# A change to a kernel

A Trainium2 kernel in raw Bass. Each change is traced through the code before it is run; then its result is given, and at the end why.

## The inputs

From the reference program:

~~~python
kernel_name = 'mk_conv_preact_d4_conv_nchw256_r4_29c0bb'
~~~

The reference program's inputs, by name, type and shape:

~~~text
x: float32 [16, 64, 16, 16]
L0_conv_od1_ca: float32 [16, 64]
L0_conv_od1_fs: float32 [64, 16]
L0_conv_od1_fc: float32 [64, 16]
L0_conv_od1_ff: float32 [64, 16]
L0_conv_od1_fw: float32 [64, 16]
L0_conv_od1_sp: float32 [1, 64, 3, 3]
L0_conv_od1_W: float32 [64, 64]
L0_conv_bn1_g: float32 [64]
L0_conv_bn1_b: float32 [64]
L0_conv_bn1_m: float32 [64]
L0_conv_bn1_v: float32 [64]
L0_conv_od2_ca: float32 [16, 64]
L0_conv_od2_fs: float32 [64, 16]
L0_conv_od2_fc: float32 [64, 16]
L0_conv_od2_ff: float32 [128, 16]
L0_conv_od2_fw: float32 [128, 16]
L0_conv_od2_sp: float32 [1, 64, 3, 3]
L0_conv_od2_W: float32 [128, 64]
L0_conv_bn2_g: float32 [128]
L0_conv_bn2_b: float32 [128]
L0_conv_bn2_m: float32 [128]
L0_conv_bn2_v: float32 [128]
L0_conv_proj_w: float32 [64, 128]
L0_conv_bn3_g: float32 [64]
L0_conv_bn3_b: float32 [64]
L0_conv_bn3_m: float32 [64]
L0_conv_bn3_v: float32 [64]
L0_conv_ca_w1: float32 [4, 64]
L0_conv_ca_w2: float32 [64, 4]
L0_conv_sa_w: float32 [1, 2, 7, 7]
L1_conv_Wk: float32 [64, 64]
L1_conv_bk: float32 [64]
L1_conv_Wq: float32 [64, 64]
L1_conv_bq: float32 [64]
L1_conv_Wv: float32 [64, 64]
L1_conv_bv: float32 [64]
L1_conv_Wr: float32 [64, 64]
L1_conv_br: float32 [64]
L1_conv_w_dw: float32 [64, 2]
L2_conv_W3: float32 [64, 64, 3, 3]
L2_conv_W1: float32 [64, 64]
L2_conv_b: float32 [64, 8]
L3_conv_w_qk: float32 [128, 64]
L3_conv_qk_g: float32 [128]
L3_conv_qk_b: float32 [128]
L3_conv_qk_m: float32 [128]
L3_conv_qk_v: float32 [128]
L3_conv_w_v: float32 [64, 64]
L3_conv_v_g: float32 [64]
L3_conv_v_b: float32 [64]
L3_conv_v_m: float32 [64]
L3_conv_v_v: float32 [64]
L3_conv_w_pe: float32 [64, 1, 5, 5]
L3_conv_pe_g: float32 [64]
L3_conv_pe_b: float32 [64]
L3_conv_pe_m: float32 [64]
L3_conv_pe_v: float32 [64]
L3_conv_w_proj: float32 [64, 64]
L3_conv_pr_g: float32 [64]
L3_conv_pr_b: float32 [64]
L3_conv_pr_m: float32 [64]
L3_conv_pr_v: float32 [64]
~~~

## The kernel

This version passes the check below. Parts that the changes do not touch are left out, as marked.

~~~python
from contextlib import ExitStack
import numpy as np
import concourse.bass as bass
from concourse import mybir
P = 128
C = 64
NB = 16
NP = NB // 2
W = 16
HW = W * W
CH = NP // 2
NG = NP // 2
# ... lines 13 to 15 left out
HD = C // HEADS
AREA = 4
AP_ = HW // AREA
# ... lines 19 to 25 stand in the diff
CONST = [("pairavg", 128), ("pairavg_by_out", 128), ("to_by_out", 128), ("ident", 128), ("own", 128), ("apart", 128), ("fold", 64), ("lap1", 2 * HW),
         ("lap2", 2 * HW), ("headmask", 4), ("spread", NG * 128), ("spsel", 3 * 128), ("eye4", 32)]
WEIGHT = [("ca1", 32), ("gates1", 4 * 128), ("sp1", 18), ("W1", 128),
# ... lines 29 to 33 left out
          ("qW", 128), ("kW", 128), ("vW", 128), ("pW", 128)]
BN1, BN2, BN3, BNQ, BNK, BNV, BNPE, BNPR = range(8)
PE_HALF = 8
NBN = 10
PARAM = [("g", NBN), ("b", NBN), ("m", NBN), ("v", NBN), ("bk", 1), ("br", 1), ("w0", 1), ("hb", 8), ("pe", 25), ("pe4", 10)]
def places(table):
    at, out = 0, {}
# ... lines 41 to 46 left out
HG = 4
STEPS_MORE = 13
DVE_TAPS = [(dy, dx) for dy in range(PE_ROWS, 5) for dx in range(5)]
# ... lines 50 to 52 left out
CHAIN = ([("norm", 0)] + [(n, 0) for n in ("ctx", "gate", "taps", "conv", "spread")] + [("y1",)]
         + [(n, 1) for n in ("ctx", "gate", "taps", "conv", "spread")]
         + [("y2", 0), ("y3", 0), ("y2", 1), ("y3", 1), ("mlp1",), ("mlp2",), ("h4T", 0), ("h4T", 1), ("conv7",),
            ("add", 0), ("add", 1)]
         + [("norm", 1), ("in1", 0), ("in1", 1), ("pyramid",), ("levels", 0), ("levels", 1), ("levels_T", 0),
            ("levels_T", 1), ("scores1", 0), ("scores1", 1), ("mix", 0), ("mix", 1), ("out1", 0), ("out1", 1)]
         + [("norm", 2), ("het", 0), ("het", 1)])
LAG = 3
SCHEDULE = []
for n in range(len(CHAIN) + LAG):
    if n < len(CHAIN):
        SCHEDULE.append((*CHAIN[n], 0))
    if n == CHAIN.index(("ctx", 1)):
        SCHEDULE.append(("later_weights",))
    if n >= LAG:
# ... lines 68 to 74 stand in the diff
    def __getitem__(self, at):
        t = at[self.axis]
        g = (t.start if isinstance(t, slice) else t) // NG
        local = slice(t.start - NG * g, t.stop - NG * g) if isinstance(t, slice) else t - NG * g
        return self.groups[g][at[:self.axis] + (local,) + at[self.axis + 1:]]
def program(nc, x_in, const_in, weight_in, param_in, out):
# ... lines 81 to 89 left out
    with ExitStack() as ctx:
# ... lines 91 to 94 left out
        psum = ctx.enter_context(nc.psum_tensor("psum", [P, 8 * 512], F32))
        def bank(n, a=0, b=512):
            return psum[:, n * 512 + a:n * 512 + b]
        X = sb("X", NP * HW).rearrange("p (t n) -> p t n", t=NP)
# ... lines 99 to 102 left out
        def cst(name):
            return const[:, const_at[name][0]:const_at[name][1]]
# ... lines 105 to 108 left out
        ident = cst("ident")
        K7 = wt("K7").rearrange("p (k c n) -> p k c n", k=NK, c=2)
        lap = [None, cst("lap1").rearrange("p (k n) -> p k n", k=NK), cst("lap2").rearrange("p (k n) -> p k n", k=NK)]
        hetW = wt("hetW").rearrange("p (q x o) -> p q x o", q=2, x=3)
        xn_pad = sb("xn_pad", NP * 324).rearrange("p (t y x) -> p t y x", t=NP, y=18)
        v_pad = sb("v_pad", NP * 400).rearrange("p (t y x) -> p t y x", t=NP, y=20)
        w4 = sb("w4", 2 * 5 * 32).rearrange("p (h x o) -> p h x o", h=2, x=5)
        small_bytes = [0]
        small = sb("small", 1200)
        def sm(cols):
            small_bytes[0] += cols
            assert small_bytes[0] <= 1200
            return small[:, small_bytes[0] - cols:small_bytes[0]]
        bn_s, bn_t, bn_ve = sm(NBN), sm(NBN), sm(NBN)
        half_neg = sm(NBN)
        w0br, hb_sum = sm(1), sm(1)
        stats = [sm(NP * 6).rearrange("p (t s) -> p t s", t=NP) for _ in range(4)]
        mv = [sm(NP * 2).rearrange("p (t s) -> p t s", t=NP) for _ in range(4)]
        gn_d, gn_d2, gn_ve, gn_rs, gn_nb = ([sm(NP) for _ in range(4)] for _ in range(5))
        xmean = sm(NP)
        ctx1, ctx2 = sm(NP), sm(NP)
        gate1, gate2, afw1, sa1, afw2, sa2 = (sm(n * NP).rearrange("p (k t) -> p k t", k=n) for n in (4, 6, 1, 1, 2, 2))
        hsum1, hsum3 = sm(NP), sm(NP)
        pooled, mlp_r = (sm(2 * NP).rearrange("p (s t) -> p s t", s=2) for _ in range(2))
        mlp_s, cag = sm(NP), sm(NP)
        sT = sm(2 * NK * NB).rearrange("p (c k i) -> p c k i", c=2, k=NK)
        kmax, kbias, ksum, krec = sm(NP), sm(NP), sm(NP), sm(NP)
# ... lines 136 to 141 stand in the diff
        orec = sb("orec", NT * HEADS).rearrange("p (t g h) -> p t g h", t=NP, g=4)
        AREA_COLS = 33300
        region = sb("region", AREA_COLS)
        used = [0]
        def take(cols):
            used[0] += cols
            assert used[0] <= AREA_COLS, used[0]
            return region[:, used[0] - cols:used[0]]
        def pairs(cols=HW, layout="p (t n) -> p t n", axis=1, **sizes):
# ... lines 151 to 153 left out
            return ByGroup([region[:, at:at + n].rearrange(layout, t=NG, **sizes)
# ... lines 155 to 165 left out
        taps_x = [[region[:, at:at + W * 18].rearrange("p (y x) -> p y x", y=W)
                   for at in (used[0] + W * 18 * i, AREA_COLS // 2 + used[0] + W * 18 * i)] for i in range(2)]
        used[0] += 2 * W * 18
# ... lines 169 to 187 left out
        xn3 = take(NP * HW).rearrange("p (t n) -> p t n", t=NP)
        q3, k3 = (take(2 * 512).rearrange("p (s t m) -> p s t m", s=2, t=8) for _ in range(2))
        km = take(2 * 4 * 512).rearrange("p (s t h m) -> p s t h m", s=2, t=8, h=HG)
# ... lines 191 to 194 left out
        e3T = take(NE * 512).rearrange("p (r n) -> p r n", r=NE)
        ob = take(2 * 256).rearrange("p (s a c) -> p s a c", s=2, a=2)
        acc, opp, yout = (xn_pad.rearrange("p t y x -> p (t y x)")[:, a * HW:b * HW].rearrange("p (s n) -> p s n", n=HW)
# ... lines 198 to 204 stand in the diff
        pairavg_loaded, const_loaded, param_loaded, w_early, w_late = (
            sem(n) for n in ("pairavg_loaded", "const_loaded", "param_loaded", "w_early", "w_late"))
        stored = [sem(f"stored{r}") for r in range(4)]
        v4_ready = [sem(f"v4_ready{r}") for r in range(2)]
        rows_ready = [sem(f"rows_ready{g}") for g in range(2)]
        names = ("half_ready pad_ready bn_ve_ready bn_pow_ready bias_ready bn_ready row_ready zero_ready zero3_ready diag_ready pe4_ready "
                 "xmean_ready y1_mm h1_ready y2_mm h2_ready y3_mm h3_ready max_ready mean_ready mlp1_mm mlp1_ready "
                 "mlp2_mm cag_tanh cag_ready h4_ready h4T_mm sT_part sT_ready conv7_mm map3_ready map3_mm  "
                 "k_mm  kbias_ready ek_ready ekT_mm ekT_ready xT_mm xT_ready vT_mm vT_ready qT_mm ql_ready "
# ... lines 214 to 220 stand in the diff
        (half_ready, pad_ready, bn_ve_ready, bn_pow_ready, bias_ready, bn_ready, row_ready, zero_ready, zero3_ready, diag_ready, pe4_ready,
         xmean_ready, y1_mm, h1_ready, y2_mm, h2_ready, y3_mm, h3_ready, max_ready, mean_ready, mlp1_mm, mlp1_ready,
         mlp2_mm, cag_tanh, cag_ready, h4_ready, h4T_mm, sT_part, sT_ready, conv7_mm, map3_ready, map3_mm,
         k_mm, kbias_ready, ek_ready, ekT_mm, ekT_ready, xT_mm, xT_ready, vT_mm, vT_ready, qT_mm, ql_ready,
# ... lines 225 to 231 stand in the diff
            [sem(f"{n}{i + 1}") for i in range(2)] for n in (
                "ctx_mm", "ctx_ready", "gate_mm", "gate_tanh", "gate_ready", "dyn_ready", "taps_mm", "taps_ready", "map_mm", "map_ready",
                "xs_ready"))
        lbias_ready, el_ready, elT_mm, elT_ready = ([sem(f"{n}_{g}") for g in range(2)] for n in (
            "lbias_ready", "el_ready", "elT_mm", "elT_ready"))
# ... lines 237 to 242 stand in the diff
        where = {}
        def claim(pe, key, sem_of_reader, value, kind="bulk"):
            n = ring[kind][claimed[kind] % len(ring[kind])]
            claimed[kind] += 1
            if n in reader:
                pe.wait_ge(*reader[n])
            reader[n] = (sem_of_reader, value)
            where[key] = n
            return n
        block = ctx.enter_context(nc.Block())
# ... lines 253 to 263 stand in the diff
            def context(i, g):
                _, _, ctx_src, ca, _, _ = conv_in[i]
                if i == 0:
# ... lines 267 to 270 left out
                n = claim(pe, ("ctx", i, g), ctx_ready[i], g + 1, "small")
                mm(bank(n, 0, NG)[0:32, :], wt(ca), ctx_src[:, NG * g:NG * (g + 1)], start=True, stop=True)\
                    .then_inc(ctx_mm[i], 1)
            def gates(i, g):
                _, ctx_, _, _, gates_w, n_gates = conv_in[i]
                pe.wait_ge(ctx_ready[i], g + 1)
                n = claim(pe, ("gate", i, g), gate_tanh[i], g + 1, "small")
# ... lines 278 to 281 left out
            def tap_sums(i, g):
# ... lines 283 to 285 left out
                pe.wait_ge(*((xn_ready[g], NG), (h1_ready, NG * (g + 1)))[i])
                n = claim(pe, ("taps", i, g), taps_ready[i], g + 1)
                for dy in range(3):
                    for tt in range(NG):
                        last = mm(bank(n, 0, HW)[32 * tt:32 * tt + 32, :], wsps[i][:, NG * g + tt, dy, :],
# ... lines 291 to 293 left out
            def shift_taps(i, g):
# ... lines 295 to 298 left out
                for dx in range(3):
                    for tt in range(NG):
                        rows = slice(32 * tt, 32 * tt + 32)
# ... lines 302 to 313 left out
            def y1(g):
# ... lines 315 to 321 left out
            def y2(jj, g):
# ... lines 323 to 329 left out
            def y3(jj, g):
# ... lines 331 to 371 left out
            def in1(jj, g):
                j = 2 * g + jj
                ts = (2 * j, 2 * j + 1)
                pe.wait_ge(xn_ready[g], 1 * NG + 2 * jj + 2)
# ... lines 376 to 384 left out
                for key, w, mm_sem, ready in (("qT", "Wq", qT_mm, ql_ready), ("vT", "Wv", vT_mm, vT_ready)):
# ... lines 386 to 457 left out
            def out_product(t):
                pe.wait_ge(mix_ready, t + 1)
                pe.wait_ge(q_ready, t // 2 + 1)
                n = claim(pe, ("y1out", t), x_ready[1], t + 1)
# ... lines 462 to 477 left out
                for t in (4 * g + 2 * jj, 4 * g + 2 * jj + 1):
                    context_out(t)
# ... lines 480 to 504 stand in the diff
                pe.wait_ge(v3_ready, t // 2 + 1)
                pe.wait_ge(twice_ready, 2 * (t + 1))
                n = claim(pe, ("va", t), va_ready, 2 * t + 2, kind)
# ... lines 508 to 510 left out
                last.then_inc(va_mm, 1)
            def block3_pos(j, dx):
                if dx == 0:
                    pe.wait_ge(v4_ready[j % 2], 16 * 16 * (j // 2 + 1))
                    claim(pe, ("pe", j), acc_start, 2 * j + 2, "pos")
                n = where[("pe", j)]
                for c in range(4):
                    last = mm(bank(n)[32 * c:32 * c + 32, :], w4[:, c % 2, dx, :],
                              v4[:, j % 2, c, :, :, dx:dx + W], start=(dx == 0), stop=(dx == 4),
                              tile_position=(0, 32 * c))
                if dx == 4:
                    last.then_inc(pe_mm, 1)
            def scores3(t):
                j = t // 2
                if t % 2 == 0:
                    pe.wait_ge(q3_ready, j + 1)
                    pe.wait_ge(km_ready, HG * (j + 1))
                banks = [claim(pe, ("s", 4 * t + r), ssub_ready, 4 * t + r + 1, "S") for r in range(4)]
                for a2 in range(2):
                    for c in range(2):
                        a = 4 * (t % 2) + 2 * a2 + c
                        for r in range(4):
                            rows = slice(32 * r, 32 * r + 32)
# ... lines 534 to 544 left out
            def values3(w):
# ... lines 546 to 548 left out
                if r == 0:
                    pe.wait_ge(va_ready, 2 * t + 2)
                    claim(pe, ("o", t), ob_ready, t + 1, "o")
                dst = bank(where[("o", t)])[:, 0:AREA * 72].rearrange("p (a b h e) -> p a b h e", a=2, b=2, h=HEADS)
                for a2 in range(2):
                    for hp in range(2):
                        h = 4 * hh + 2 * hp
                        at = (2 * a2 + hp) * 128
                        for c in range(2):
                            half = slice(64 * c, 64 * c + 64)
# ... lines 559 to 563 left out
            def back3(t):
                pe.wait_ge(ob_ready, t + 1)
                n = claim(pe, ("oT", t), opp_ready, t + 1, "M")
                for a2 in range(2):
                    last = tr(bank(n, a2 * 128, a2 * 128 + 128), ob[:, t % 2, a2, :], ident)
                last.then_inc(oT_mm, 1)
            def out3(t):
                pe.wait_ge(opp_ready, t + 1)
# ... lines 572 to 579 stand in the diff
                     "levels": levels1, "levels_T": levels_T, "scores1": scores1, "mix": mix1, "out1": out1, "het": het,
                     "start3": start3}
            for name, *at in SCHEDULE:
                if name in steps:
                    steps[name](*at)
            scores3(0)
            pe.wait_ge(diag_ready, 3)
            for w in range(NT + STEPS_MORE):
                t, r = divmod(w, 4)
                j, r8 = divmod(w, 8)
                if r == 0 and 1 <= t < NP:
# ... lines 591 to 595 left out
                if r == 1 and 0 <= t - 3 < NP:
                    back3(t - 3)
                if r == 3 and 0 <= t - 3 < NP:
                    out3(t - 3)
                if j + 1 < CH and r8 in (0, 2, 4):
                    block3_in(j + 1, "vkq"[r8 // 2])
                if w == 0:
                    block3_v(0, "M")
                if r8 == 6 and j + 1 < CH:
                    block3_v(2 * (j + 1), "M")
                if w == 1 or (r8 == 2 and 1 <= j < CH):
# ... lines 607 to 614 stand in the diff
            small_n = [0]
            stats_at = {}
            def step(ins):
# ... lines 618 to 633 left out
            def gn_variance(l, g):
                dve.wait_ge(gn_avg[g], l + 1)
                dve.wait_ge(gn_mv[g], NG * (l + 1))
                n = where[("gn", l, g)]
                avg = bank(n, 0, 8).rearrange("p (t s) -> p t s", t=4)
                c = slice(4 * g, 4 * g + 4)
                step(v.tensor_tensor(gn_d[l][:, c], mv[l][:, c, 0], avg[:, :, 0], ALU.subtract))
                step(v.tensor_tensor(gn_d2[l][:, c], gn_d[l][:, c], gn_d[l][:, c], ALU.mult))
                v.scalar_tensor_tensor(out=gn_ve[l][:, c], in0=gn_d2[l][:, c], scalar=GN_EPS, in1=avg[:, :, 1],
                                       op0=ALU.add, op1=ALU.add).then_inc(gn_var[g], 1)
            def gn_coefs(l, g):
# ... lines 645 to 648 left out
                v.scalar_tensor_tensor(out=gn_nb[l][:, c], in0=avg[:, :, 0], scalar=-1.0, in1=gn_rs[l][:, c],
                                       op0=ALU.mult, op1=ALU.mult).then_inc(gn_coef[g], 1)
            def gn_apply(l, t, dst):
                dve.wait_ge(gn_coef[t // NG], l + 1)
# ... lines 653 to 655 left out
                v.tensor_scalar(dst, src, gn_rs[l][:, t:t + 1], gn_nb[l][:, t:t + 1], ALU.mult, ALU.add)\
                    .then_inc(xn_ready[t // NG], 1)
            dve.wait_ge(param_loaded, 16)
            v.tensor_scalar(bn_ve, par("v"), 1e-5, None, ALU.add).then_inc(bn_ve_ready, 1)
# ... lines 660 to 664 left out
            def norm(l, g):
                if l == 0:
# ... lines 667 to 672 left out
                    v.tensor_tensor(xmean[:, c], gn_d[0][:, c], gn_rs[0][:, c], ALU.mult).then_inc(xmean_ready, 1)
# ... lines 674 to 680 left out
                else:
                    dve.wait_ge(y1out_mm, NP)
                    later_norm(3, g, lambda t: xn3[:, t, :])
            def context(i, g):
                dve.wait_ge(ctx_mm[i], g + 1)
                v.tensor_scalar((ctx1, ctx2)[i][0:32, NG * g:NG * (g + 1)], bank(where[("ctx", i, g)], 0, NG)[0:32, :],
                                (1.0, 1.0 / HW)[i], 0.0, ALU.mult, ALU.max).then_inc(ctx_ready[i], 1)
            def gates(i, g):
                if i == 0 and g == 0:
# ... lines 690 to 692 left out
                    v.tensor_tensor(bn_t, par("b"), bn_t, ALU.subtract).then_inc(bn_ready, 1)
                    dve.wait_ge(bn_ready, 1)
                gate = (gate1, gate2)[i]
                c = slice(NG * g, NG * (g + 1))
                dve.wait_ge(gate_tanh[i], g + 1)
                v.tensor_scalar(gate[:, :, c], gate[:, :, c], 0.5, 0.5, ALU.mult, ALU.add).then_inc(gate_ready[i], 1)
                dve.wait_ge(gate_ready[i], g + 1)
                v.tensor_tensor(wsps[i][:, c, :, 0:6],
                                wt(("sp1", "sp2")[i]).rearrange("p (y o) -> p y o", y=3).unsqueeze(1).broadcast_to([P, NG, 3, 6]),
                                gate[:, 0, c].unsqueeze(2).unsqueeze(3).broadcast_to([P, NG, 3, 6]), ALU.mult)\
                    .then_inc(dyn_ready[i], 1)
                v.tensor_tensor((wd1, wd2)[i][:, c, :], wt(("W1", "W2")[i]).unsqueeze(1).broadcast_to([P, NG, 128]),
                                gate[:, 1, c].unsqueeze(2).broadcast_to([P, NG, 128]), ALU.mult)\
# ... lines 706 to 708 left out
                step(v.tensor_tensor(afw[:, :, c], gate[:, 2:2 + m, c], gate[:, 2 + m:2 + 2 * m, c], ALU.mult))
                bn = (BN1, BN2)[i]
                v.tensor_scalar(sa[:, :, c], afw[:, :, c], bn_s[:, bn:bn + 1], 0.5, ALU.mult, ALU.mult)\
                    .then_inc(dyn_ready[i], 1)
            def map_input(i, g):
                xsrc, xdst = ((xn0, xs0), (h1, hs1))[i]
                for j in (2 * g, 2 * g + 1):
                    c = slice(2 * j, 2 * j + 2)
                    dve.wait_ge(map_ready[i], 2 * j + 2)
                    dve.wait_ge(*((xn_ready[g], 2 * (j % 2) + 2), (h1_ready, 2 * j + 2))[i])
                    v.scalar_tensor_tensor(out=xdst[:, c, :], in0=sp_map[i][:, c, :], scalar=1.0,
                                           in1=xsrc[:, c, W:W + HW], op0=ALU.add, op1=ALU.mult).then_inc(xs_ready[i], 1)
            def later_weights():
# ... lines 722 to 727 stand in the diff
                j = 2 * g + jj
                dve.wait_ge(h3_ready, 2 * j + 2)
                v.tensor_reduce(pooled[:, 1, 2 * j:2 * j + 2], h3[:, 2 * j:2 * j + 2, :], X_AXIS, ALU.max)\
                    .then_inc(max_ready, 1)
            def channel_mlp1(g):
                c = slice(NG * g, NG * (g + 1))
                dve.wait_ge(h3_ready, NG * (g + 1))
                v.tensor_scalar(pooled[:, 0, c], hsum3[:, c], 1.0 / HW, None, ALU.mult).then_inc(mean_ready, 1)
# ... lines 736 to 739 left out
                v.tensor_tensor(mlp_s[0:8, c], mlp_r[0:8, 0, c], mlp_r[0:8, 1, c], ALU.add).then_inc(mlp1_ready, 1)
            def tokens4(jj, g):
                j = 2 * g + jj
                if jj == 0:
                    own = cag[:, NG * g:NG * (g + 1)]
                    dve.wait_ge(cag_tanh, g + 1)
                    v.tensor_scalar(own, own, 0.5, 0.5, ALU.mult, ALU.add).then_inc(cag_ready, 1)
                dve.wait_ge(cag_ready, g + 1)
                for t in (2 * j, 2 * j + 1):
                    v.tensor_scalar(h4[:, t, :], h3[:, t, :], cag[:, t:t + 1], None, ALU.mult).then_inc(h4_ready, 1)
                dve.wait_ge(h4T_mm, j + 1)
                src = bank(where[("h4T", j)]).rearrange("p (q k b c) -> p q k b c", q=2, k=NK, b=2)
                for ch, op in ((0, ALU.add), (1, ALU.max)):
# ... lines 753 to 756 left out
            def mean4(g):
                dve.wait_ge(sT_part, 4 * (g + 1))
                own_images = sT[:, 0, :, GB * g:GB * (g + 1)]
                v.tensor_scalar(own_images, own_images, 1.0 / C, None, ALU.mult).then_inc(sT_ready, 1)
            def add0(jj, g):
# ... lines 762 to 767 left out
                v.scalar_tensor_tensor(out=X[:, c, :].rearrange("p t n -> p (t n)"),
                                       in0=x_add[:, c, :].rearrange("p t n -> p (t n)"), scalar=0.5,
                                       in1=X[:, c, :].rearrange("p t n -> p (t n)"), op0=ALU.mult, op1=ALU.add)\
                    .then_inc(x_ready[0], 1)
# ... lines 772 to 775 left out
            def keys_max(j):
# ... lines 777 to 780 left out
                v.tensor_scalar(kbias[:, c], kmax[:, c], -1.0, par("bk"), ALU.mult, ALU.add).then_inc(kbias_ready, 1)
            def level_max(j, s):
                c = slice(2 * j, 2 * j + 2)
                if s == 0:
                    src = xn1[:, c, :]
                    dve.wait_ge(xn_ready[j // 2], 1 * NG + 2 * (j % 2) + 2)
# ... lines 787 to 791 left out
                v.tensor_scalar(lbias[s][:, c], lmax[s][:, c], -1.0, None, ALU.mult).then_inc(lbias_ready[j // 2], 1)
            def tokens(j):
                c = slice(2 * j, 2 * j + 2)
                for key, mm_sem, dst, row, ready in (("qT", qT_mm, qT, "bq_row", ql_ready), ("vT", vT_mm, vT, "bv_row", vT_ready)):
                    dve.wait_ge(mm_sem, j + 1)
                    v.tensor_tensor(dst[:, c, :, :].rearrange("p t k c -> p (t k) c"),
                                    bank(where[(key, j)]).rearrange("p (t c) -> p t c", t=4),
                                    wt(row).unsqueeze(1).broadcast_to([P, 4, 128]), ALU.add).then_inc(ready, 1)
# ... lines 800 to 814 left out
            def scores_in(t):
                dve.wait_ge(a_mm, t + 1)
                n = where[("a", t)]
                v.tensor_tensor(att[:, t, :, :], bank(n, 0, 384).rearrange("p (s c) -> p s c", s=3),
                                cst("apart").unsqueeze(1).broadcast_to([P, 3, 128]), ALU.add).then_inc(amask_ready, 1)
                v.tensor_tensor(ctxT[:, t, :], bank(n, 384, 512), cst("own"), ALU.mult).then_inc(ctxT_ready, 1)
# ... lines 821 to 824 left out
                v.scalar_tensor_tensor(out=abias[:, t, :], in0=amax[:, t, :], scalar=-1.0, in1=lrec[:, t, :],
                                       op0=ALU.mult, op1=ALU.mult).then_inc(arec_ready, 1)
            def mixing(j):
                c = slice(2 * j, 2 * j + 2)
                ts = (2 * j, 2 * j + 1)
# ... lines 830 to 846 left out
                for t in ts:
                    dve.wait_ge(cw_mm, t + 1)
                    dve.wait_ge(dve_small, at[t])
                    v.scalar_tensor_tensor(out=mix2[:, t, 0:128], in0=bank(where[("cw", t)], 0, 128),
                                           scalar=krec[:, t:t + 1], in1=mix[:, t, 0:128],
                                           op0=ALU.mult, op1=ALU.add).then_inc(mix_ready, 1)
            def add_out1(t):
                dve.wait_ge(y1out_mm, t + 1)
                v.scalar_tensor_tensor(out=X[:, t, :], in0=bank(where[("y1out", t)], 0, HW), scalar=w0br,
                                       in1=X[:, t, :], op0=ALU.add, op1=ALU.add).then_inc(x_ready[1], 1)
                gn_stats(2, t, x_ready[1], t + 1)
# ... lines 858 to 873 left out
            def out1(jj, g):
# ... lines 875 to 879 left out
            def het(jj, g):
                j = 2 * g + jj
                for t in (2 * j, 2 * j + 1):
# ... lines 883 to 888 stand in the diff
                    dve.wait_ge(zero3_ready, 7)
                src = bank(where[("va", t)]).rearrange("p (a g h d) -> p a g h d", a=AREA, g=8, h=2)
                for hh in range(2):
                    half = slice(64 * hh, 64 * hh + 64)
                    dst = va[half, 4 * t:4 * t + 4, :, :, :].rearrange("p t b (g h) e -> p t (b g) h e", h=2)
                    v.tensor_copy(dst[:, :, :, hh, 0:8], src[half, :, :, hh, :]).then_inc(va_ready, 1)
            def tap(t, i):
                dy, dx = DVE_TAPS[i]
                win = v_pad[:, t, dy:dy + W, dx:dx + W]
                a = acc[:, t % 4, :].rearrange("p (y x) -> p y x", y=W)
                if i == 0:
                    dve.wait_ge(pe_mm, t // 2 + 1)
                    q = t % 2
                    prev = bank(where[("pe", t // 2)], q * HW, (q + 1) * HW).rearrange("p (y x) -> p y x", y=W)
                    done_sem = acc_start
                else:
                    if i == 1:
                        dve.wait_ge(acc_start, t + 1)
                    else:
                        dve.wait_ge(acc_step, (ND - 1) * 2 * (t // 2) + 2 * (i - 2) + t % 2 + 1)
                    prev, done_sem = a, acc_step
                v.scalar_tensor_tensor(out=a, in0=win, scalar=pe_w[:, 5 * PE_ROWS + i:5 * PE_ROWS + i + 1], in1=prev,
                                       op0=ALU.mult, op1=ALU.add).then_inc(done_sem, 1)
# ... lines 912 to 923 left out
            def normalise(t):
# ... lines 925 to 930 left out
                v.tensor_tensor(ob[:, t % 2, :, :].rearrange("p a (b h d) -> p (a b) h d", b=2, h=HEADS), src[:, :, :, 0:8],
                                orec[:, t, :, :].unsqueeze(3).broadcast_to([P, 4, HEADS, HD]), ALU.mult)\
                    .then_inc(ob_ready, 1)
            def add_pos(t):
                dve.wait_ge(oT_mm, t + 1)
                dve.wait_ge(acc_step, (ND - 1) * 2 * (t // 2 + 1) - 1 + t % 2)
                if t >= 2:
                    dve.wait_ge(y3out_mm, t - 1)
                v.scalar_tensor_tensor(out=opp[:, t % 2, :], in0=bank(where[("oT", t)], 0, HW), scalar=bn_t[:, BNPE:BNPE + 1],
                                       in1=acc[:, t % 4, :], op0=ALU.add, op1=ALU.add).then_inc(opp_ready, 1)
            def add_out3(t):
# ... lines 942 to 945 left out
                v.scalar_tensor_tensor(out=yout[:, t % 4, :], in0=bank(where[("y3out", t)], 0, HW),
                                       scalar=bn_s[:, BNPR:BNPR + 1], in1=X[:, t, :], op0=ALU.mult, op1=ALU.add)\
                    .then_inc(yout_ready, 1)
# ... lines 949 to 955 stand in the diff
            dve.wait_ge(diag_ready, 3)
            for w in range(NT + STEPS_MORE):
                t, r = divmod(w, 4)
                j, r8 = divmod(w, 8)
                if r == 0 and 0 <= t - 2 < NP:
                    normalise(t - 2)
                if r == 0 and 0 <= t - 4 < NP:
                    add_out3(t - 4)
                if r == 2 and 0 <= t - 3 < NP:
# ... lines 965 to 973 left out
                if w in (1, 2):
                    values_in(w - 1)
                if r8 == 7 and j + 1 < CH:
# ... lines 977 to 983 stand in the diff
            a = nc.scalar
            def gates(i, g):
                act.wait_ge(gate_mm[i], g + 1)
                n_gates = (4, 6)[i]
                a.activation((gate1, gate2)[i][:, :, NG * g:NG * (g + 1)],
                             bank(where[("gate", i, g)], 0, n_gates * NG).rearrange("p (k t) -> p k t", k=n_gates),
                             ACT.Tanh, scale=0.5).then_inc(gate_tanh[i], 1)
            def taps_out(i, g):
                act.wait_ge(taps_mm[i], g + 1)
                a.activation(taps_x[i][g][:, :, 1:1 + W], bank(where[("taps", i, g)], 0, HW).rearrange("p (y x) -> p y x", y=W),
                             ACT.Copy).then_inc(taps_ready[i], 1)
            def input_gate(i, g):
                for t in range(NG * g, NG * (g + 1)):
                    act.wait_ge(map_mm[i], t + 1)
                    a.activation(sp_map[i][:, t, :], bank(where[("map", i, t)], 0, HW), ACT.Tanh,
                                 scale=0.5).then_inc(map_ready[i], 1)
            def silu1(g):
                act.wait_ge(dyn_ready[0], 3 * (g + 1))
                for t in range(NG * g, NG * (g + 1)):
                    act.wait_ge(y1_mm, t // 2 + 1)
                    q = t % 2
                    a.activation(h1[:, t, W:W + HW], bank(where[("y1", t // 2)], q * HW, (q + 1) * HW), ACT.Silu,
                                 scale=sa1[:, 0, t:t + 1], bias=bn_t[:, BN1:BN1 + 1], accum_out=hsum1[:, t:t + 1])\
                        .then_inc(h1_ready, 1)
            def silu2(jj, g):
                act.wait_ge(dyn_ready[1], 3 * (g + 1))
                for t in (4 * g + 2 * jj, 4 * g + 2 * jj + 1):
                    for b in range(2):
                        act.wait_ge(y2_mm, 2 * t + b + 1)
                        a.activation(h2[:, t, b, :], bank(where[("y2", t, b)], 0, HW), ACT.Silu,
                                     scale=sa2[:, b, t:t + 1], bias=bn_t[:, BN2:BN2 + 1]).then_inc(h2_ready, 1)
            def silu3(jj, g):
                for t in (4 * g + 2 * jj, 4 * g + 2 * jj + 1):
                    act.wait_ge(y3_mm, t + 1)
                    a.activation(h3[:, t, :], bank(where[("y3", t)], 0, HW), ACT.Silu, scale=bn_s[:, BN3:BN3 + 1],
                                 bias=bn_t[:, BN3:BN3 + 1], accum_out=hsum3[:, t:t + 1]).then_inc(h3_ready, 1)
            def het_out(jj, g):
                j = 2 * g + jj
                act.wait_ge(bias_ready, 2)
                act.wait_ge(het_mm, j + 1)
                for q in range(2):
                    a.activation(X[:, 2 * j + q, :], bank(where[("het", j)], q * HW, (q + 1) * HW), ACT.Identity, bias=hb_sum)\
                        .then_inc(x_ready[2], 1)
# ... lines 1027 to 1034 left out
            def exp_keys(j):
                act.wait_ge(kbias_ready, j + 1)
                for q in range(2):
                    t = 2 * j + q
                    a.activation(ek[:, t, :], bank(where[("k", j)], q * HW, (q + 1) * HW), ACT.Exp,
                                 bias=kbias[:, t:t + 1], accum_out=ksum[:, t:t + 1]).then_inc(ek_ready, 1)
            def copy_T(key, mm_sem, step, j, dst, ready):
                act.wait_ge(mm_sem, step + 1)
                a.activation(dst[:, :, 2 * j:2 * j + 2, :].rearrange("p k t c -> p t k c"),
                             bank(where[(*key, step)]).rearrange("p (t k c) -> p t k c", t=2, k=NK), ACT.Copy)\
                    .then_inc(ready, 1)
# ... lines 1046 to 1072 left out
            def channel_softmax(t):
                act.wait_ge(arec_ready, t + 1)
                for s in range(3):
                    last = a.activation(att[:, t, s, :], att[:, t, s, :], ACT.Exp, scale=lrec[:, t, s:s + 1],
                                        bias=abias[:, t, s:s + 1], accum_out=asum[:, t, s:s + 1])
# ... lines 1078 to 1101 left out
            def block3_q(j):
                act.wait_ge(q3_mm, j + 1)
                if j >= 2:
                    act.wait_ge(s_mm, 8 * (j - 1))
                a.activation(q3[:, j % 2, :, :].rearrange("p t m -> p (t m)"), bank(where[("q3", j)]), ACT.Identity,
                             scale=bn_s[:, BNQ:BNQ + 1], bias=bn_t[:, BNQ:BNQ + 1]).then_inc(q3_ready, 1)
            def block3_k(j):
                act.wait_ge(k3_mm, j + 1)
                a.activation(k3[:, j % 2, :, :].rearrange("p t m -> p (t m)"), bank(where[("k3", j)]), ACT.Identity,
                             scale=bn_s[:, BNK:BNK + 1], bias=bn_t[:, BNK:BNK + 1]).then_inc(k3_ready, 1)
            def block3_v(j):
                act.wait_ge(v3_mm, j + 1)
                a.activation(v_pad[:, 2 * j:2 * j + 2, 2:18, 2:18],
# ... lines 1115 to 1121 stand in the diff
                             ACT.Copy, scale=cst("headmask")[:, h:h + 1]).then_inc(km_ready, 1)
            def exp3(u):
                act.wait_ge(ssub_ready, u + 1)
                if u >= NE:
                    act.wait_ge(e3T_mm, u - NE + 1)
                a.activation(e3[:, u % NE, :], s_sub[:, u % NE, :], ACT.Exp, scale=HD ** -0.5).then_inc(e3_ready, 1)
            def probs_out(u):
                act.wait_ge(e3T_mm, u + 1)
                if u >= NE:
                    act.wait_ge(o_mm, u - NE + 1)
# ... lines 1132 to 1142 stand in the diff
                if name in steps:
                    steps[name](*at)
            for w in range(NT + 2):
                j, r8 = divmod(w, 8)
                if w >= 2:
# ... lines 1148 to 1153 stand in the diff
                    if r8 == 2:
                        block3_k(j + 1)
                    if r8 == 4:
                        block3_q(j + 1)
                    for h in {3: (0,), 4: (1,), 5: (2,), 6: (3,)}.get(r8, ()):
                        masked_keys(j + 1, h)
        @block.gpsimd
        def _(pool):
            g_ = nc.gpsimd
            g_.memset(half_neg, -0.5).then_inc(half_ready, 1)
            def zero_pads(i):
                for g in range(2):
                    ts = slice(NG * g, NG * (g + 1))
                    rows = (xn0, h1)[i][:, ts, :].rearrange("p t (y x) -> p t y x", x=W)
                    g_.memset(rows[:, :, 0:W + 2:W + 1, :], 0.0).then_inc(pad_ready, 1)
                    g_.memset(wsps[i][:, ts, :, 6:32], 0.0).then_inc(pad_ready, 1)
                    g_.memset(taps_x[i][g][:, :, 0:W + 2:W + 1], 0.0).then_inc(pad_ready, 1)
            def zero_borders():
                g_.memset(xn_pad[:, :, 0:18:17, :], 0.0).then_inc(zero_ready, 1)
                g_.memset(xn_pad[:, :, 1:17, 0:18:17], 0.0).then_inc(zero_ready, 1)
# ... lines 1174 to 1176 left out
            def gn_power(l, g):
                pool.wait_ge(gn_var[g], l + 1)
                c = slice(4 * g, 4 * g + 4)
# ... lines 1180 to 1189 left out
            g_.tensor_scalar(pe_w, par("pe"), bn_s[:, BNPE:BNPE + 1], None, ALU.mult).then_inc(diag_ready, 1)
            pool.wait_ge(diag_ready, 1)
            pool.wait_ge(const_loaded, 16)
            for h in range(2):
                c = slice(5 * h, 5 * h + 5)
                g_.tensor_scalar(pe4_w[:, c], par("pe4")[:, c], bn_s[:, PE_HALF + h:PE_HALF + h + 1], None, ALU.mult)\
                    .then_inc(pe4_ready, 1)
                pool.wait_ge(pe4_ready, h + 1)
                g_.tensor_tensor(w4[:, h, :, :], cst("eye4").unsqueeze(1).broadcast_to([P, 5, 32]),
                                 pe4_w[:, c].unsqueeze(2).broadcast_to([P, 5, 32]), ALU.mult).then_inc(diag_ready, 1)
# ... lines 1200 to 1206 stand in the diff
                pool.wait_ge(zero3_ready, 5 + hh)
                half = slice(64 * hh, 64 * hh + 64)
                ones = va[half, :, :, :, :].rearrange("p t b (g h) e -> p (t b g) h e", h=2)
                g_.memset(ones[:, :, hh, 8], 1.0).then_inc(zero3_ready, 1)
            pool.wait_ge(zero3_ready, 7)
            def shifted_input(t):
                pool.wait_ge(xn_ready[t // NG], 3 * NG + t % NG + 1)
                g_.tensor_scalar(X[:, t, :], X[:, t, :], bn_t[:, BNPR:BNPR + 1], None, ALU.add).then_inc(xt_ready, 1)
            def values_twice(j):
                pool.wait_ge(v3_ready, j + 1)
                if j:
                    pool.wait_ge(va_mm, 2 * j)
                for t in (2 * j, 2 * j + 1):
                    at = 4 * (t % 2)
                    for r in range(2):
                        g_.tensor_copy(v_twice[:, at:at + 4, r, :].rearrange("p t (y x) -> p t y x", y=4),
                                       v_pad[:, t, 2:18, 2:18].rearrange("p (t y) x -> p t y x", t=4))\
                            .then_inc(twice_ready, 1)
            values_twice(0)
            gn_power(3, 1)
            for t in range(NP):
# ... lines 1228 to 1232 left out
        def _(sp):
            def load_x(j):
                sp.dma_start(X[:, 2 * j:2 * j + 2, :], x_dram[:, 2 * j:2 * j + 2, :]).then_inc(x_loaded[j], 16)
            load_x(0)
            sp.dma_start(param, param_in).then_inc(param_loaded, 16)
            load_x(1)
            head = const_at["pairavg"][1]
            sp.dma_start(const[:, 0:head], const_in[:, 0:head]).then_inc(pairavg_loaded, 16)
            cut = weight_at["K7"][0]
            sp.dma_start(weight[:, 0:cut], weight_in[:, 0:cut]).then_inc(w_early, 16)
            load_x(2)
# ... lines 1244 to 1256 stand in the diff
                if j >= 2:
                    sp.wait_ge(pe_mm, j - 1)
                for c in range(4):
# ... lines 1260 to 1267 stand in the diff
            shifted_values(2)
            for t in range(NP):
                if t % 2 == 0 and t // 2 + 3 < CH:
                    shifted_values(t // 2 + 3)
                sp.wait_ge(yout_ready, t + 1)
                sp.dma_start(out_dram[:, t, :], yout[:, t % 4, :]).then_inc(stored[t % 4], 16)
            for r in range(4):
                sp.wait_ge(stored[r], 16 * NP // 4)
# ... lines 1276 to 1282 left out
    at, n = places(table)
# ... lines 1284 to 1289 left out
def constants():
# ... lines 1291 to 1294 left out
    def blur(ksize, sigma):
# ... lines 1296 to 1300 left out
        dy, dx = y[:, None] - y[None] + r, x[:, None] - x[None] + r
# ... lines 1302 to 1315 left out
        for dx in range(3):
# ... lines 1317 to 1333 left out
def layout(i):
# ... lines 1335 to 1353 left out
    def het_rows(p):
        outs = np.arange(p, C, 2)
        same, cross = (np.asarray(BY_GROUP)[32 * s:32 * s + 32] for s in (p, 1 - p))
        rows = np.zeros((4, 32, 3, 32), np.float32)
# ... lines 1358 to 1400 left out
~~~

## The check

Each version is built for the chip and then run in the instruction-level simulator with its race detector on. The run must end, and the outputs must be finite and agree with the reference within bounds. A version can fail by a data race, a semaphore race, a deadlock, NaN or inf, wrong values, a read of memory that it has not written, or a refusal by the build. The simulator fills memory that was never written with NaN and refuses most reads of bytes that still belong to an earlier tile. The race detector takes semaphore waits and drains, with what follows from them, as order. Queue order serves between TensorE's matmuls and transposes, except in the row-tile case below; on another engine it does not order a compute instruction's write after an earlier compute instruction's read, whatever the distance. It also counts as data races, when nothing orders them, two engines on one PSUM bank and 32-partition quadrant, reads included; two matmuls from different row tiles of one tiling mode into one bank and quadrant; and two Pool instructions in which different Q7 cores both read or both write the same 16 partitions, the cores being counted from each operand's start partition. A wait on an engine's compute instruction covers its earlier compute instructions. Most reads of SBUF or PSUM bytes last written under another tensor's name are refused, padding included.

## Change 1, to the kernel above

~~~diff
--- before.py
+++ after.py
@@ -19,7 +19,8 @@
 NT = NP * AREA
 MASKED = -1e30
 ROWS = (W + 2) * W
-ROWS_X = W * (W + 2)
+ROWS_X = (W + 2) * (W + 2)
+SPAN_X = (NG - 1) * ROWS_X + W * (W + 2)
 BY_GROUP = [16 * u + 8 * s + e for s in range(2) for u in range(4) for e in range(8)]
 BY_OUT = [2 * k + s for s in range(2) for k in range(32)]
 GN_EPS = 1e-5
@@ -68,7 +69,7 @@
         SCHEDULE.append((*CHAIN[n - LAG], 1))
 del SCHEDULE[SCHEDULE.index(("het", 0, 0)):]
 SCHEDULE += [(*step, 1) for step in CHAIN[CHAIN.index(("norm", 2)) - LAG + 1:CHAIN.index(("norm", 2))]]
-SCHEDULE += [("het", 0, 0), ("norm", 2, 1), ("het", 1, 0), ("norm", 3, 0), ("het", 0, 1), ("start3",), ("het", 1, 1)]
+SCHEDULE += [("norm", 2, 1), ("het", 0, 0), ("het", 1, 0), ("norm", 3, 0), ("start3",)]
 class ByGroup:
     def __init__(self, groups, axis):
         self.groups, self.axis = groups, axis
@@ -136,6 +137,7 @@
         lmax, lbias = ([sm(NP) for _ in range(3)] for _ in range(2))
         lsum, lrec = (sm(3 * NP).rearrange("p (t s) -> p t s", t=NP) for _ in range(2))
         pe_w, pe4_w = sm(25), sm(10)
+        km_s, km_t = sm(HG), sm(HG)
         amax, abias, asum, arec = (sm(3 * NP).rearrange("p (t s) -> p t s", t=NP) for _ in range(4))
         qmax, qsum, qrec = (sm(NP * NK * 2) for _ in range(3))
         smax = sb("smax", NT * HEADS).rearrange("p (t h) -> p t h", t=NT)
@@ -198,7 +200,7 @@
                           for a, b in ((0, 4), (4, 6), (6, 10)))
         v4 = take(2 * 4 * 2 * 320).rearrange("p (s c t y x) -> p s c t y x", s=2, c=4, t=2, y=16)
         v_twice = take(8 * 2 * AP_).rearrange("p (t r m) -> p t r m", t=8, r=2)
-        het_in = [region[:, at:at + 4 * NG * ROWS_X].rearrange("p (q t y x) -> p q t y x", q=4, t=NG, y=W)
+        het_in = [region[:, at:at + 4 * NG * ROWS_X].rearrange("p (q n) -> p q n", q=4)
                   for at in (NP * HW, used[0])]
         assert NP * HW + 4 * NG * ROWS_X <= AREA_COLS // 2 <= used[0] <= AREA_COLS - 4 * NG * ROWS_X
         x_loaded = [sem(f"x_loaded{j}") for j in range(CH)]
@@ -214,7 +216,7 @@
                  " qsub_ready qexp_ready   qsm_ready q_mm q_ready "
                  "lT_mm lT_ready l_mm  a_mm amask_ready ctxT_ready "
                  "amax_ready arec_ready att_ready cw_mm mix_ready y1out_mm  "
-                 "het_mm q3_mm q3_ready k3_mm k3_ready km_ready v3_mm v3_ready twice_ready va_mm va_ready pe_mm acc_start acc_step "
+                 "het_mm q3_mm q3_ready k3_mm k3_ready km_ready kms_ready v3_mm v3_ready twice_ready va_mm va_ready pe_mm acc_start acc_step "
                  "s_mm smax_ready ssub_ready e3_ready e3T_mm e3T_ready o_mm orec_ready ob_ready oT_mm opp_ready "
                  "y3out_mm xt_ready yout_ready dve_small").split()
         S = {n: sem(n) for n in names}
@@ -225,7 +227,7 @@
          qsub_ready, qexp_ready, qsm_ready, q_mm, q_ready,
          lT_mm, lT_ready, l_mm, a_mm, amask_ready, ctxT_ready,
          amax_ready, arec_ready, att_ready, cw_mm, mix_ready, y1out_mm,
-         het_mm, q3_mm, q3_ready, k3_mm, k3_ready, km_ready, v3_mm, v3_ready, twice_ready, va_mm, va_ready, pe_mm, acc_start, acc_step,
+         het_mm, q3_mm, q3_ready, k3_mm, k3_ready, km_ready, kms_ready, v3_mm, v3_ready, twice_ready, va_mm, va_ready, pe_mm, acc_start, acc_step,
          s_mm, smax_ready, ssub_ready, e3_ready, e3T_mm, e3T_ready, o_mm, orec_ready, ob_ready, oT_mm, opp_ready,
          y3out_mm, xt_ready, yout_ready, dve_small) = (S[n] for n in names)
         (ctx_mm, ctx_ready, gate_mm, gate_tanh, gate_ready, dyn_ready, taps_mm, taps_ready, map_mm, map_ready, xs_ready) = (
@@ -237,6 +239,10 @@
         x_ready = [sem(f"x{l}_ready") for l in range(1, 4)]
         gn_mv, gn_avg, gn_var, gn_pow, gn_coef, xn_ready = (
             [sem(f"{n}_{g}") for g in range(2)] for n in ("gn_mv", "gn_avg", "gn_var", "gn_pow", "gn_coef", "xn_ready"))
+        xn_flat = xn_pad.rearrange("p t y x -> p (t y x)")
+        def rows_from(g, q):
+            same, cross = (64 * (q // 2) + 32 * s for s in (q % 2, 1 - q % 2))
+            return [(c, (NG * g) * ROWS_X + dy * (W + 2)) for c, dy in ((same, 0), (same, 1), (same, 2), (cross, 1))]
         ring = {"bulk": [0, 1, 2, 3, 4, 5], "small": [6, 7]}
         claimed = {"bulk": 0, "small": 0}
         reader = {}
@@ -253,11 +259,11 @@
         @block.tensor
         def _(pe):
             mm, tr = nc.tensor.matmul, nc.tensor.transpose
-            def group_means(l, g):
+            def group_means(l, g, kind="small"):
                 pe.wait_ge(gn_mv[g], NG * (l + 1))
                 if l == 0:
                     pe.wait_ge(pairavg_loaded, 16)
-                n = claim(pe, ("gn", l, g), gn_coef[g], l + 1, "small")
+                n = claim(pe, ("gn", l, g), gn_coef[g], l + 1, kind)
                 mm(bank(n, 0, 8), cst("pairavg_by_out" if l == 3 else "pairavg"), mv[l][:, 4 * g:4 * g + 4, :].rearrange("p t s -> p (t s)"),
                    start=True, stop=True).then_inc(gn_avg[g], 1)
             conv_in = [(xn0, ctx1, xmean, "ca1", "gates1", 4), (h1, ctx2, hsum1, "ca2", "gates2", 6)]
@@ -480,25 +486,28 @@
             def out1(jj, g):
                 for t in (4 * g + 2 * jj, 4 * g + 2 * jj + 1):
                     out_product(t)
-            def het(jj, g):
-                j = 2 * g + jj
-                n = claim(pe, ("het", j), x_ready[2], 2 * j + 2)
+            def het(jj, g, kind="bulk"):
+                j = 2 * g + jj
+                n = claim(pe, ("het", j), x_ready[2], 2 * j + 2, kind)
                 mm(bank(n), cst("to_by_out"), X[:, 2 * j:2 * j + 2, :].rearrange("p t n -> p (t n)"), start=True, stop=False)
                 pe.wait_ge(rows_ready[g], 16 * 16)
+                rows = het_in[g].rearrange("p q (t y x) -> p q t y x", t=NG, y=W + 2)
                 for dx in range(3):
                     for q in range(4):
                         last = mm(bank(n)[32 * q:32 * q + 32, :], hetW[:, q % 2, dx, :],
-                                  het_in[g][:, q, 2 * jj:2 * jj + 2, :, dx:dx + W], start=False, stop=(dx == 2),
+                                  rows[:, q, 2 * jj:2 * jj + 2, 0:W, dx:dx + W], start=False, stop=(dx == 2),
                                   tile_position=(0, 32 * q))
                 last.then_inc(het_mm, 1)
             ring.update(S=[0, 1, 2, 3], T=[4], M=[5], pos=[6], o=[7])
             claimed.update(S=0, T=0, M=0, pos=0, o=0)
-            def block3_in(j, which):
+            def block3_in(j, which, kind="M"):
                 pe.wait_ge(xn_ready[j // 2], 3 * NG + 2 * (j % 2) + 2)
                 key, w, mm_sem, ready, v = {"q": ("q3", "qW", q3_mm, q3_ready, j + 1),
-                                            "k": ("k3", "kW", k3_mm, k3_ready, j + 1),
+                                            "k": ("k3", "kW", k3_mm, k3_ready, j),
                                             "v": ("v3", "vW", v3_mm, v3_ready, j + 1)}[which]
-                n = claim(pe, (key, j), ready, v, "M")
+                if which == "k" and j == 0:
+                    ready, v = km_ready, HG
+                n = claim(pe, (key, j), ready, v, kind)
                 mm(bank(n), wt(w), xn3[:, 2 * j:2 * j + 2, :].rearrange("p t n -> p (t n)"), start=True, stop=True)\
                     .then_inc(mm_sem, 1)
             def block3_v(t, kind):
@@ -572,8 +581,8 @@
                 n = claim(pe, ("y3out", t), yout_ready, t + 1, "M")
                 mm(bank(n, 0, HW), wt("pW"), opp[:, t % 2, :], start=True, stop=True).then_inc(y3out_mm, 1)
             def start3():
-                for which in "vkq":
-                    block3_in(0, which)
+                for which, kind in (("k", "M"), ("v", "o"), ("q", "pos")):
+                    block3_in(0, which, kind)
             steps = {"norm": group_means, "ctx": context, "gate": gates, "taps": tap_sums, "conv": shift_taps,
                      "y1": y1, "y2": y2, "y3": y3, "mlp1": channel_mlp1,
                      "mlp2": channel_mlp2, "h4T": tokens4, "conv7": conv7, "add": add0, "in1": in1, "pyramid": pyramid,
@@ -607,8 +616,10 @@
                     block3_v(2 * j + 1, "pos")
                 if j < CH and 3 <= r8 < 8:
                     block3_pos(j, r8 - 3)
-                if w == 1:
-                    group_means(3, 1)
+                if w in (2, 3):
+                    het(w - 2, 1, "o")
+                if w == 4:
+                    group_means(3, 1, "M")
         @block.vector
         def _(dve):
             v = nc.vector
@@ -722,6 +733,8 @@
                 dve.wait_ge(w_late, 16)
                 dve.wait_ge(const_loaded, 16)
                 v.tensor_tensor(w0br, par("w0"), par("br"), ALU.mult).then_inc(bias_ready, 1)
+                for at, of in ((km_s, bn_s), (km_t, bn_t)):
+                    v.tensor_scalar(at, cst("headmask"), of[:, BNK:BNK + 1], None, ALU.mult).then_inc(kms_ready, 1)
                 v.tensor_reduce(hb_sum, par("hb"), X_AXIS, ALU.add).then_inc(bias_ready, 1)
                 v.tensor_tensor(wr_s, wt("Wr"), wt("w0_row"), ALU.mult).then_inc(row_ready, 1)
             def pool_max(jj, g):
@@ -883,6 +896,12 @@
                     gn_stats(3, t, x_ready[2], t + 1)
                 if jj:
                     gn_aggr(3, g)
+            def first_keys():
+                dve.wait_ge(kms_ready, 2)
+                dve.wait_ge(k3_mm, 1)
+                for h in range(HG - 1):
+                    v.tensor_scalar(km[:, 0, :, h, :], bank(where[("k3", 0)]).rearrange("p (t m) -> p t m", t=8),
+                                    km_s[:, h:h + 1], km_t[:, h:h + 1], ALU.mult, ALU.add).then_inc(km_ready, 1)
             def values_in(t):
                 dve.wait_ge(va_mm, t + 1)
                 if t == 0:
@@ -949,7 +968,7 @@
             steps = {"norm": norm, "ctx": context, "gate": gates, "spread": map_input,
                      "later_weights": later_weights, "y3": pool_max, "mlp1": channel_mlp1, "h4T": tokens4,
                      "conv7": mean4, "add": add0, "in1": in1, "levels": levels1, "scores1": scores1, "mix": mix1,
-                     "out1": out1, "het": het}
+                     "out1": out1, "het": het, "start3": first_keys}
             for name, *at in SCHEDULE:
                 if name in steps:
                     steps[name](*at)
@@ -977,7 +996,9 @@
                     values_in(2 * (j + 1))
                 if r8 == 3 and 1 <= j < CH:
                     values_in(2 * j + 1)
-                if w == 2:
+                if w in (3, 4):
+                    het(w - 3, 1)
+                if w == 5:
                     norm(3, 1)
         @block.scalar
         def _(act):
@@ -1115,7 +1136,7 @@
                              bank(where[("v3", j)]).rearrange("p (t y x) -> p t y x", t=2, y=W), ACT.Identity,
                              scale=bn_s[:, BNV:BNV + 1], bias=bn_t[:, BNV:BNV + 1]).then_inc(v3_ready, 1)
             def masked_keys(j, h):
-                act.wait_ge(k3_ready, j + 1)
+                act.wait_ge(k3_ready, j)
                 if j >= 2:
                     act.wait_ge(s_mm, 8 * (j - 1))
                 a.activation(km[:, j % 2, :, h, :], k3[:, j % 2, :, :],
@@ -1132,11 +1153,20 @@
                 a.activation(e3T[:, u % NE, :], bank(where[("e3T", u)]), ACT.Copy).then_inc(e3T_ready, 1)
             def start3():
                 block3_v(0)
-                block3_k(0)
+                act.wait_ge(kms_ready, 2)
+                a.activation(km[:, 0, :, 3, :], bank(where[("k3", 0)]).rearrange("p (t m) -> p t m", t=8),
+                             ACT.Identity, scale=km_s[:, 3:4], bias=km_t[:, 3:4]).then_inc(km_ready, 1)
                 block3_q(0)
-                for h in range(HG):
-                    masked_keys(0, h)
-            steps = {"gate": gates, "taps": taps_out, "conv": input_gate, "y1": silu1, "y2": silu2, "y3": silu3,
+            def rows_of_groups(g, blocks):
+                act.wait_ge(xn_ready[g], 3 * NG)
+                for q in blocks:
+                    for s, (c, at) in enumerate(rows_from(g, q)):
+                        act.dma_start(het_in[g][32 * s:32 * s + 32, q, 0:SPAN_X], xn_flat[c:c + 32, at:at + SPAN_X])\
+                            .then_inc(rows_ready[g], 16)
+            def second_blocks(l, g):
+                if l == 2:
+                    rows_of_groups(g, (2, 3))
+            steps = {"norm": second_blocks, "gate": gates, "taps": taps_out, "conv": input_gate, "y1": silu1, "y2": silu2, "y3": silu3,
                      "mlp2": channel_gate, "conv7": spatial_gate, "in1": in1, "pyramid": pyramid_out,
                      "levels": levels1, "levels_T": levels_T, "scores1": scores1, "het": het_out, "start3": start3}
             for name, *at in SCHEDULE:
@@ -1148,6 +1178,8 @@
                     probs_out(w - 2)
                 if w < NT:
                     exp3(w)
+                if w in (2, 3):
+                    het_out(w - 2, 1)
                 if j + 1 < CH:
                     if r8 == 0:
                         block3_v(j + 1)
@@ -1200,7 +1232,7 @@
             for name, *at in SCHEDULE:
                 if name == "norm" and at[0] in (1, 2):
                     gn_power(*at)
-            pool.wait_ge(x_ready[1], NP)
+            pool.wait_ge(xn_ready[1], 3 * NG)
             g_.memset(va.rearrange("p t b h e -> p (t b h e)"), 0.0).then_inc(zero3_ready, 1)
             gn_power(3, 0)
             for hh in range(2):
@@ -1244,13 +1276,11 @@
             load_x(3)
             sp.dma_start(const[:, head:const_n], const_in[:, head:const_n]).then_inc(const_loaded, 16)
             sp.dma_start(weight[:, cut:weight_n], weight_in[:, cut:weight_n]).then_inc(w_late, 16)
-            def rows_of_groups(g):
+            def rows_of_groups(g, blocks):
                 sp.wait_ge(xn_ready[g], 3 * NG)
-                ts = slice(NG * g, NG * (g + 1))
-                for q in range(4):
-                    same, cross = (64 * (q // 2) + 32 * s for s in (q % 2, 1 - q % 2))
-                    for s, (c, dy) in enumerate(((same, 0), (same, 1), (same, 2), (cross, 1))):
-                        sp.dma_start(het_in[g][32 * s:32 * s + 32, q, :, :, :], xn_pad[c:c + 32, ts, dy:dy + W, :])\
+                for q in blocks:
+                    for s, (c, at) in enumerate(rows_from(g, q)):
+                        sp.dma_start(het_in[g][32 * s:32 * s + 32, q, 0:SPAN_X], xn_flat[c:c + 32, at:at + SPAN_X])\
                             .then_inc(rows_ready[g], 16)
             def shifted_values(j):
                 sp.wait_ge(v3_ready, j + 1)
@@ -1260,8 +1290,8 @@
                     for s in range(PE_ROWS):
                         sp.dma_start(v4[32 * s:32 * s + 32, j % 2, c, :, :, :],
                                      v_pad[32 * c:32 * c + 32, 2 * j:2 * j + 2, s:s + W, :]).then_inc(v4_ready[j % 2], 16)
-            rows_of_groups(0)
-            rows_of_groups(1)
+            rows_of_groups(0, (0, 1))
+            rows_of_groups(1, (0, 1))
             sp.wait_ge(x_ready[1], NP)
             shifted_values(0)
             shifted_values(1)
~~~

### Trace

1. Hunks in order.
   - ROWS_X goes from 288 to 324 and SPAN_X = 3*324+288 = 1260.
   - The tail of SCHEDULE drops both group 1 `het` steps.
   - `km_s`, `km_t` add 8 columns of `small`.
   - `het_in` becomes flat with pitch 324.
   - `kms_ready` is added, and `rows_from` gives the DMA sources.
   - `group_means`, `het` and `block3_in` take a ring kind.
   - PE `start3` issues k on "M" (bank 5), v on "o" (bank 7) and q on "pos" (bank 6).
   - PE runs `het(.,1)` at w=2,3 and `group_means(3,1)` at w=4.
   - DVE computes `km_s`/`km_t`, gains `first_keys`, and has `het` at w=3,4 and `norm(3,1)` at w=5.
   - ACT `masked_keys` waits one `k3_ready` less, and `start3` writes km head 3 from PSUM.
   - ACT issues half of the row DMAs and runs `het_out` at w=2,3.
   - Pool waits on `xn_ready[1]` before the va memset; SP keeps blocks 0 and 1.

2. Does the flat source stay in bounds? The largest start is 4*324+2*18 = 1332, and 1332+1260 = 2592 = 8*324, exactly the width of `xn_pad`. For g=0, 36+1260 = 1296, the group's edge, so group 1 bytes are not touched. The matmul reads up to 3*324+15*18+2+15 = 1259, inside the 1260 written. Closed.

3. Placement. `het_in[0]` covers 2048..7232, below 16650. It now reaches further into km: q3/k3 take 2048..4096, km slot 0 takes 4096..6144 and slot 1 starts at 6144. The first write to km follows `k3_mm`, whose matmul is behind `het(1,0)` on PE, and a wait on an engine's compute instruction covers its earlier compute instructions. Ordered. `het_in[1]` starts at `used[0]`, past the block 3 buffers. The assertion now needs `used[0] <= 28116`; the terms at lines 191 to 194 are left out, so that total cannot be formed.

4. `small`: counted with NK=2, the running total before the addition is about 1093 columns, and 8 more gives about 1101, under 1200.

5. Row DMAs: 4 blocks times 4 copies times 16 gives 256 on `rows_ready[g]` from SP and ACT together, and PE waits for 16*16. Only the full count can satisfy it. ACT's wait `act.wait_ge(xn_ready[g], 3 * NG)` covers the group's normalised rows, and the Pool border memsets come earlier through `gn_power` and `gn_coef`. Does ACT block at ("norm",2,0)? It waits for DVE's norm at the same place in the schedule, which needs only PE and Pool. No cycle.

6. Pool: `xn_ready[1]` at 12 comes from DVE after every `add_out1`, and these waited on `y1out_mm` up to 8. That is at least as strong as the old `x_ready[1]` wait for the memset of va.

7. `km_ready` count. The first three come from `for h in range(HG - 1)` on DVE and one from ACT, 4 in all. `scores3(0)` waits for 4, and the bank 5 claim for block 1's first input also waits for `(km_ready, 4)`. `masked_keys(1, h)` needs `block3_k(1)`, hence `k3_mm` 2, which PE issues only after that. No later increment can stand in for a missing one. The shifted `k3_ready` values (j for block j, from j=1) agree in `claim`, `block3_k` and `masked_keys`.

8. `km_s`/`km_t`: written in `later_weights` after `const_loaded`, with `kms_ready` reaching 2. Both readers wait for 2. `bn_s`/`bn_t` are complete through `bn_ready`.

9. PSUM bank 5 during start3. The k product of block 0 fills `bank(n)`, 128 partitions, in bank 5. Who reads it?
   - DVE: `dve.wait_ge(kms_ready, 2)`, `dve.wait_ge(k3_mm, 1)`, then three `v.tensor_scalar(km[:, 0, :, h, :], bank(where[("k3", 0)])...`.
   - ACT: `block3_v(0)` (waits `v3_mm` 1), `act.wait_ge(kms_ready, 2)`, then `a.activation(km[:, 0, :, 3, :], bank(where[("k3", 0)])...`.

   The km destinations are disjoint (heads 0 to 2 against head 3), but both engines read all four quadrants of one bank.

10. Does anything order those readers? ACT would need to follow `km_ready` 3, or DVE to follow ACT's increment. `kms_ready` was reached long before, in `later_weights`. `v3_mm` 1 comes from PE: its claim of bank 7 can wait on an earlier user's `gn_coef[1]`, and its input wait is `xn_ready[0]` at 14. DVE issues both before `first_keys`, so neither puts ACT behind the three DVE reads. In the other direction `k3_mm` 1 says nothing of ACT. PE's own wait on `km_ready` 4 comes after both readers.

11. Can the timing separate them anyway? PE issues k then v back to back, so DVE starts its three 512-element PSUM reads as ACT does `block3_v(0)` on bank 7. ACT then turns to bank 5 with no further blocking wait. The Trainium skill's PSUM page counts a ScalarE read with a VectorE read on one bank and quadrant as a collision, disjoint columns included. The check counts unordered reads of this kind as a race. The previous version had ACT alone read that bank in `block3_k(0)`. The suspicion stands.

12. Remaining places. Bank 7: v (reader `v3_ready` 1), `het(0,1)` at w=2 (reader `x_ready[2]` 6), `het(1,1)` at w=3 (reader 8), then `("o", 0)`. If `values3(0)` ran on PE before `het(1,1)`, PE would wait for `ob_ready` 1. The offset of `values3` is in left-out lines, though `normalise(t - 2)` at w=8 fits a first call at w=4. Bank 6: q, then `block3_v(1,"pos")` behind `q3_ready` 1, then pos at w=3 behind `va_ready` 4, which DVE gives at w=2. `group_means(3,1,"M")` at w=4 needs DVE's `het(1,1)` at w=4, fed by ACT's w=3, with `scores3(1)` issued earlier in the same PE step. No cycle in the printed lines.

13. Weighing. The row packing, counts and schedule hold where the lines are printed; `used[0]` and the `values3` offset stay open, without evidence against them. The fault that holds on every schedule is the missing order between DVE's `first_keys` and ACT's head 3 read of bank 5. The forecast is a data race reported as a PSUM bank conflict at start3.

Verdict before the run: it fails with a data race (chance of passing: 6 in 100).

### Result

The version failed with a data race.

~~~text
PsumBankConflict: PSUM bank conflict (core 0): Activation READ(psum) and the earlier DVE READ(psum) both use PSUM bank 5, partitions 0-31, and nothing orders them: the earlier instruction is DVE instruction #364 and engine Activation is only synchronized with DVE instructions through #359.
Prior Instruction I-2507 : DVE TensorScalarPtr out=[dt.float32@region_set+4224:[[33300, 128], [256, 8], [1, 64]]] in=[dt.float32@psum_set+2560:[[4096, 128], [1, 512]], dt.float32@small_set+903:[[1200, 128], [1, 1]], dt.float32@small_set+907:[[1200, 128], [1, 1]]] op0=AluOpType.mult reverse0=False op1=AluOpType.add reverse1=False apply_transpose=False is_tensor_scalar_addr=False is_scalar_tensor_tensor=False is_tensor_tensor_scan=False negate_second_output=False  update:S[km_ready]++1
Current Instruction I-3213 : ACT Activation wait:S[kms_ready]>=2 out=[dt.float32@region_set+4288:[[33300, 128], [256, 8], [1, 64]]] in=[dt.float32@psum_set+2560:[[4096, 128], [1, 512]], dt.float32@small_set+908:[[1200, 128], [1, 1]], dt.float32@small_set+904:[[1200, 128], [1, 1]], 0] func=ActivationFunctionType.Identity  update:S[km_ready]++1
~~~

## Trying a fix

Steps 9 to 11 found this fault. Activation's head 3 read of bank 5 (I-3213) waits only for `kms_ready` 2, which covers DVE through #359, while DVE's read I-2507 is #364. Activation has to wait for `km_ready` 3, DVE's three reads.

~~~diff
--- before.py
+++ after.py
@@ -1154,5 +1154,5 @@
             def start3():
                 block3_v(0)
-                act.wait_ge(kms_ready, 2)
+                act.wait_ge(km_ready, HG - 1)
                 a.activation(km[:, 0, :, 3, :], bank(where[("k3", 0)]).rearrange("p (t m) -> p t m", t=8),
                              ACT.Identity, scale=km_s[:, 3:4], bias=km_t[:, 3:4]).then_inc(km_ready, 1)
~~~

Only DVE can supply the first three `km_ready` increments, since ACT's own follows the wait. The count therefore covers all three bank 5 reads and also the earlier `km_s` and `km_t` writes. DVE's `first_keys` needs only `k3_mm` 1, issued before ACT's q is needed, so no cycle appears. PE's wait for 4 still holds both readers. What remains is a hidden second fault, in the left-out `values3` timing on bank 7 or the reordered group 1 steps. Chance of passing: 82 in 100.

The patched version passed the check.

The pass confirms that ACT's head 3 read now follows DVE's three reads; the patched version was not run on a chip. This cures the fault and keeps the split of the heads. It gives up the overlap of ACT's head 3 work, and of `block3_q(0)` queued behind it, with `first_keys`. The forecast's "needs only `k3_mm` 1" is false: `first_keys` also waits for `kms_ready` 2. Its statement that `kms_ready` 2 covers DVE through #359 is false too. That semaphore reaches 2 in `later_weights`, long before. The #359 fits `xn_ready[0]` 14, which reaches ACT through PE and `v3_mm` 1: two more normalised rows and the three reads follow, and I-2507, by its output address, is the read for head 2. The feared second fault did not appear.

## Why change 1 failed

Two engines may not access one bank and quadrant unordered, even when both only read. The check states this, and the Trainium skill's PSUM page gives ScalarE read against VectorE read as a measured `PSUM_COLLISION`, mostly with wrong data. A chip would be harmed whenever the reads overlap; this kernel's overlap on a chip was not run. Before the change, the single reader of the bank, ACT in `block3_k(0)`, made an order between two readers unnecessary.

The trace in hindsight. Steps 9 and 10 decided it and hold: two readers of bank 5, and no wait between them in either direction. The message bears out step 10's point that PE's waits carry ACT only part of the way.

Recounted: 1332+1260 = 2592, 7232, 28116, 1093+8 = 1101 and the `km_ready` total of 4 all hold.

Step 3's `used[0]` and step 12's `values3` offset were declared open. Step 12's "`scores3(1)` issued earlier in the same PE step" also rests on left-out lines. The repair touches none of these places and the patched version runs to the end, so the check shows neither an assertion failure nor a deadlock there.

To carry over. When work on one PSUM tile is split between VectorE and ScalarE, look for waits that order their accesses to that bank and quadrant, reads included. Disjoint destinations and a shared wait on the producing matmul do not supply that order.
